# Graph network forward pass: relational means and degree-normalised convolutions

A Trainium2 kernel in raw Bass, and a series of changes to it. Each change is traced through the code, then its result is given.

The kernel sorts edges into slots, builds per-type adjacency counts, and runs graph layers whose fp32 operands are split into high and low parts for the matmuls. In `build_adjacency`, VectorE writes the one-hot buffers `is_src` and `is_dst` lot by lot, PE multiplies them into PSUM, and ScalarE copies each key's counts out; `onehots_ready`, `onehots_free`, `counted` and `copied` order these steps. In `add_means`, the sync queue loads weights and target lists, Pool gathers source rows and scatters results, PE forms per-unit sums in `ps_g` and products in `ps_y`, and ScalarE and VectorE split operands and evacuate PSUM. Within a stage, order between engines comes from explicit semaphores, and `semaphores` clears the ones it made when the stage ends.

## The inputs

The reference program's inputs, by name, type and shape:

~~~text
x: float32 [625, 768]
src: int32 [10625]
dst: int32 [10625]
edge_type_3: int32 [10625]
edge_type_34: int32 [10625]
node_type_3: int32 [625]
L0_gnn_W_rel: float32 [34, 768, 768]
L0_gnn_W_root: float32 [768, 768]
L0_gnn_b_rgcn: float32 [768]
L0_gnn_W_gcn: float32 [768, 768]
L0_gnn_b_gcn: float32 [768]
L1_gnn_W1: float32 [768, 768]
L1_gnn_b1: float32 [768]
L1_gnn_W2: float32 [768, 768]
L1_gnn_b2: float32 [768]
L2_gnn_node_emb: float32 [3, 128]
L2_gnn_w_rel1: float32 [3, 896, 896]
L2_gnn_w_root1: float32 [896, 896]
L2_gnn_b1: float32 [896]
L2_gnn_w_rel2: float32 [3, 896, 768]
L2_gnn_w_root2: float32 [896, 768]
L2_gnn_b2: float32 [768]
L2_gnn_w_rel3: float32 [3, 768, 768]
L2_gnn_w_root3: float32 [768, 768]
L2_gnn_b3: float32 [768]
L3_gnn_W: float32 [768, 768]
L3_gnn_b: float32 [768]
~~~

## The kernel

This version passes the check below. Parts that the changes do not touch are left out, as marked.

~~~python
from contextlib import ExitStack
import concourse.bass as bass
from concourse import mybir
ALU = mybir.AluOpType
ACT = mybir.ActivationFunctionType
AX_X = mybir.AxisListType.X
F32 = mybir.dt.float32
F32R = mybir.dt.float32r
F16 = mybir.dt.float16
I32 = mybir.dt.int32
U16 = mybir.dt.uint16
N = 625
NT = 5
NP = N // NT
NPC = NP + 1
NC = NT * NPC
PART = (3 * NPC, 2 * NPC)
BANK = 512
LEFT = BANK - PART[0]
E = 10625
EP = 125
EC = E // EP
SLOT = 128
EPS = 1e-5
def column(n_tile):
    return n_tile * NPC
def slots_of(keys, lot=1):
    return (E // (lot * SLOT) + keys + (lot > 1)) * lot
def semaphores(nc, tag, ctx):
    made = []
    def clear():
        nc.clear_and_free_semaphores(made)
        nc.all_engine_barrier()
    ctx.callback(clear)
    def sem(name):
        made.append(nc.alloc_semaphore(f"{tag}_{name}"))
        return made[-1]
    return sem
def sort_edges(nc, tag, src, dst, etype, keys, lot, slot_src, slot_dst, counts, lots=None, tile_of=None):
# ... lines 40 to 43 left out
    with ExitStack() as ctx:
        def sb(name, shape, dt):
            return ctx.enter_context(nc.sbuf_tensor(f"{tag}_{name}", shape, dt))
# ... lines 47 to 68 left out
        lo_i = sb("lo_i", [EP, EC], I32)
        hi = sb("hi", [EP, EC], F32)
        slot_iota = sb("slot_iota", [EP, SLOT, chunk], F16)
        tile_iota = sb("tile_iota", [EP, slots], F16)
        slot_of = sb("slot_of", [EP, EC], F16)
        loads = sb("loads", [EP, 2, EC], F16)
        is_slot = sb("is_slot", [EP, 2, SLOT, chunk], F16)
        at_slot = sb("at_slot", [EP, 2, 2, SLOT, chunk], F16)
        is_tile = sb("is_tile", [EP, 2, chunk, slots], F16)
        lots_i = sb("lots_i", [EP, keys], I32)
        ps_cnt = ctx.enter_context(nc.psum_tensor(f"{tag}_ps_cnt", [EP, 2, BANK], F32))
        ps_slot = ctx.enter_context(nc.psum_tensor(f"{tag}_ps_slot", [SLOT, 2, BANK], F32))
        loaded = sem("loaded")
# ... lines 82 to 90 left out
        def _(sp):
            for i, a in enumerate((src, dst, etype)):
                sp.dma_start(raw[:, i, :], a.rearrange("(p c) -> p c", p=EP)).then_inc(loaded, 16)
        @block.gpsimd
        def _(pool):
            nc.gpsimd.iota(key_iota[:], [[1, keys]], base=0, channel_multiplier=0,
                           allow_small_or_imprecise_dtypes=True).then_inc(consts_ready, 1)
            nc.gpsimd.iota(tile_iota[:], [[1, slots]], base=0, channel_multiplier=0,
                           allow_small_or_imprecise_dtypes=True).then_inc(consts_ready, 1)
            nc.gpsimd.memset(ones[:], 1.0).then_inc(consts_ready, 1)
            nc.gpsimd.memset(zeros[:], 0.0).then_inc(consts_ready, 1)
            nc.gpsimd.memset(lower[:], 1.0).then_inc(consts_ready, 1)
            pool.wait_ge(consts_ready, 5)
            nc.gpsimd.affine_select(out=lower[:], in_=lower[:], compare_op=ALU.is_gt, fill=0.0, base=0,
                                    pattern=[[1, EP]], channel_multiplier=-1).then_inc(consts_ready, 1)
            nc.gpsimd.iota(slot_iota[:], [[1, SLOT], [0, chunk]], base=0, channel_multiplier=0,
                           allow_small_or_imprecise_dtypes=True).then_inc(consts_ready, 1)
        @block.vector
        def _(dve):
            chain = [0]
            def then(ins):
                chain[0] += 1
                ins.then_inc(step, 1)
                dve.wait_ge(step, chain[0])
            v = nc.vector
# ... lines 116 to 168 left out
            for n in range(EC // chunk):
                if n >= 2:
                    dve.wait_ge(chunk_used, n - 1)
                at = slice(n * chunk, (n + 1) * chunk)
                def over_slots(row):
                    return row[:, at].unsqueeze(1).broadcast_to([EP, SLOT, chunk])
                if n == 0:
                    dve.wait_ge(consts_ready, 7)
                then(v.tensor_tensor(is_slot[:, n % 2], slot_iota[:], over_slots(slot_of), ALU.is_equal))
                for c in range(chunk):
                    col = n * chunk + c
                    v.tensor_scalar(is_tile[:, n % 2, c, :], tile_iota[:], hi[:, col:col + 1], None, ALU.is_equal)
                for i in range(2):
                    last = v.tensor_tensor(at_slot[:, n % 2, i], is_slot[:, n % 2], over_slots(loads[:, i, :]), ALU.mult)
                last.then_inc(chunk_ready, 1)
            dve.wait_ge(done, 1)
            then(v.tensor_scalar(slot_src[:, 0:slots], ps_slot[:, 0, 0:slots], 1.0, None, ALU.subtract))
            then(v.tensor_scalar(slot_dst[:, 0:slots], ps_slot[:, 1, 0:slots], 1.0, None, ALU.subtract))
        @block.tensor
        def _(pe):
            pe.wait_ge(consts_ready, 6)
            pe.wait_ge(counted, 1)
            nc.tensor.matmul(ps_cnt[:, 0, 0:keys], lower[:], part_cnt[:], start=True, stop=True)
            nc.tensor.matmul(ps_cnt[:, 1, 0:keys], ones[:, 0:EP], part_cnt[:], start=True, stop=True).then_inc(summed, 1)
            for n in range(EC // chunk):
                pe.wait_ge(chunk_ready, n + 1)
                for c in range(chunk):
                    for i in range(2):
                        last = nc.tensor.matmul(ps_slot[:, i, 0:slots], at_slot[:, n % 2, i, :, c], is_tile[:, n % 2, c, :],
                                                start=(n == 0 and c == 0),
                                                stop=(n == EC // chunk - 1 and c == chunk - 1))
                last.then_inc(chunk_used, 1)
            pe.wait_ge(chunk_used, EC // chunk)
            nc.tensor.nop().then_inc(done, 1)
def build_adjacency(nc, tag, keys, lot, types, slot_src, slot_dst, counts, adj, adj_all, dinv, ident):
    assert keys % 2 == 0
    with ExitStack() as ctx:
        def sb(name, shape, dt):
            return ctx.enter_context(nc.sbuf_tensor(f"{tag}_{name}", shape, dt))
        sem = semaphores(nc, tag, ctx)
        node_iota = sb("node_iota", [SLOT, NC], F16)
        is_src = sb("is_src", [SLOT, 2, lot, NP], F16)
        is_dst = sb("is_dst", [SLOT, 2, lot, NC], F16)
        zeros = sb("zeros", [SLOT, NP], F16)
        cnt = sb("cnt", [NP, keys, NC], U16)
        total = sb("total", [NP, NT, NC], F32)
        ones = sb("ones", [NP, 2], F32)
        deg = sb("deg", [NP, NT], F32)
        tmp = sb("tmp", [NP, NT], F32)
        ps = ctx.enter_context(nc.psum_tensor(f"{tag}_ps", [NP, 2, 2 * BANK], F32))
        ps_deg = ctx.enter_context(nc.psum_tensor(f"{tag}_ps_deg", [NP, NT, 2], F32))
# ... lines 220 to 231 left out
        def lot_number(i):
            return nc.s_assert_within(i, 0, lots - 1, skip_runtime_bounds_check_because="all edges fit slots_of tiles")
        block = ctx.enter_context(nc.Block())
        @block.gpsimd
        def _(pool):
            nc.gpsimd.iota(node_iota[:], [[1, NC]], base=0, channel_multiplier=0,
                           allow_small_or_imprecise_dtypes=True).then_inc(consts_ready, 1)
            nc.gpsimd.memset(zeros[:], 0.0).then_inc(consts_ready, 1)
            nc.gpsimd.memset(ones[:], 1.0).then_inc(consts_ready, 1)
        @block.vector
        def _(dve):
            chain = [0]
            def then(ins):
                chain[0] += 1
                ins.then_inc(step, 1)
                dve.wait_ge(step, chain[0])
            v = nc.vector
            dve.wait_ge(consts_ready, 3)
            first = dve.value_load(counts[0:1, 0, keys - 1:keys], min_val=0, max_val=lots - 1)
            last = dve.value_load(counts[0:1, 1, keys - 1:keys], min_val=1, max_val=lots)
            with dve.Fori(0, first + last) as n:
                i = lot_number(n)
                dve.wait_ge(onehots_free, i + 1)
                for j in range(lot):
                    at = bass.ds(lot * i + j, 1)
                    v.tensor_scalar(is_src[:, i % 2, j, :], node_iota[:, 0:NP], slot_src[:, at], None, ALU.is_equal)
                    ins = v.tensor_scalar(is_dst[:, i % 2, j, :], node_iota[:], slot_dst[:, at], None, ALU.is_equal)
                ins.then_inc(onehots_ready, 1)
            dve.wait_ge(copied, keys + 2)
            for t in range(1, types):
                before = cnt[:, 0:NT, :] if t == 1 else adj_all[:]
                then(v.tensor_tensor(adj_all[:], before, cnt[:, t * NT:(t + 1) * NT, :], ALU.add))
            for k in range(NT):
                own = adj_all[:, k, column(k):column(k) + NP]
                last = v.tensor_tensor(own, own, ident[0:NP, 0:NP], ALU.add)
            then(last)
            v.tensor_copy(total[:], adj_all[:]).then_inc(summed, 1)
            dve.wait_ge(degrees_ready, 1)
            then(v.tensor_copy(deg[:], ps_deg[:, :, 0]))
            v.reciprocal(dinv[:], deg[:]).then_inc(inverted, 1)
            dve.wait_ge(rooted, 1)
            newton_rsqrt(v, then, dinv[:], deg[:], tmp[:])
        @block.tensor
        def _(pe):
            t = nc.tensor
            pe.wait_ge(consts_ready, 3)
            t.nop().then_inc(onehots_free, 2)
            with pe.Fori(0, keys // 2) as pair:
                for b in range(2):
                    key = 2 * pair + b
                    pe.wait_ge(copied, key + 1)
                    for at in (LEFT, BANK):
                        t.matmul(ps[:, b, at:at + 2], zeros[:], zeros[:, 0:2], start=True, stop=False)
                    first = pe.value_load(counts[0:1, 0, bass.ds(key, 1)], min_val=0, max_val=lots - 1)
                    number = pe.value_load(counts[0:1, 1, bass.ds(key, 1)], min_val=1, max_val=lots)
                    with pe.Fori(first, first + number) as n:
                        i = lot_number(n)
                        pe.wait_ge(onehots_ready, i + 1)
                        for j in range(lot):
                            for h in range(2):
                                cols = slice(0, PART[0]) if h == 0 else slice(PART[0], NC)
                                at = LEFT if h == 0 else BANK
                                mm = t.matmul(ps[:, b, at:at + PART[h]], is_src[:, i % 2, j, :],
                                              is_dst[:, i % 2, j, cols], start=False, stop=False, skip_group_check=True)
                        mm.then_inc(onehots_free, 1)
                    for at in (LEFT, BANK):
                        mm = t.matmul(ps[:, b, at:at + 2], zeros[:], zeros[:, 0:2], start=False, stop=True)
                    mm.then_inc(counted, 1)
            pe.wait_ge(summed, 1)
            for d in range(NT):
                for k in range(NT):
                    last = t.matmul(ps_deg[:, d, :], total[:, k, column(d):column(d) + NP], ones[:],
                                    start=(k == 0 and d == 0), stop=(k == NT - 1 and d == NT - 1),
                                    skip_group_check=True)
            last.then_inc(degrees_ready, 1)
        @block.scalar
        def _(act):
            nc.scalar.preload_act_table(ACT.Sqrt)
            nc.scalar.nop().then_inc(copied, 2)
            with act.Fori(0, keys // 2) as pair:
                for b in range(2):
                    act.wait_ge(counted, 2 * pair + b + 1)
                    nc.scalar.copy(cnt[:, bass.ds(2 * pair + b, 1), :].rearrange("p k c -> p (k c)"),
                                   ps[:, b, LEFT:LEFT + NC]).then_inc(copied, 1)
            act.wait_ge(inverted, 1)
            nc.scalar.activation(dinv[:], dinv[:], ACT.Sqrt).then_inc(rooted, 1)
        @block.sync
        def _(sp):
            sp.wait_ge(copied, keys + 2)
            sp.dma_start(adj.rearrange("k p c -> p k c"), cnt[:]).then_inc(stored, 16)
            sp.wait_ge(stored, 16)
# ... lines 323 to 327 left out
def normalise(nc, tag, x, h, extra=None):
    width = x.shape[2]
    with ExitStack() as ctx:
        def sb(name, shape, dt):
            return ctx.enter_context(nc.sbuf_tensor(f"{tag}_{name}", shape, dt))
# ... lines 333 to 352 left out
            def _(sp):
                with nc.allow_non_contiguous_dma(reason="five node types per partition"):
                    sp.dma_start(type_i[:], types.rearrange("(k p) -> p k", p=NP)).then_inc(loaded, 16)
                sp.dma_start(emb_rows[:], emb.unsqueeze(0).broadcast_to([NP, rows, dim])).then_inc(loaded, 16)
        @block.scalar
        def _(act):
            act.wait_ge(inverted, 1)
            nc.scalar.activation(rstd[:], rstd[:], ACT.Sqrt).then_inc(rooted, 1)
        @block.vector
        def _(dve):
            chain = [0]
            def then(ins):
                chain[0] += 1
                ins.then_inc(step, 1)
                dve.wait_ge(step, chain[0])
            v = nc.vector
# ... lines 369 to 397 left out
def layer(nc, tag, h, width, out_width, bias, w_rel, relations, adj=None, w_root=None, adj_all=None, dinv=None,
# ... lines 399 to 404 left out
    with ExitStack() as ctx:
        def sb(name, shape, dt):
            return ctx.enter_context(nc.sbuf_tensor(f"{tag}_{name}", shape, dt))
# ... lines 408 to 422 left out
        ps_g = ctx.enter_context(nc.psum_tensor(f"{tag}_ps_g", [128, 2, 2 * BANK], F32))
        ps_o = ctx.enter_context(nc.psum_tensor(f"{tag}_ps_o", [128, 2, 2, BANK], F32))
# ... lines 425 to 444 left out
        def sums_before(r):
            return (fc if root else 0) + r * per
        def step_of(r):
            return r + root
        def all_nodes(cols):
            return cols.rearrange("p (k c) -> p k c", c=NPC)[:, :, 0:NP]
        block = ctx.enter_context(nc.Block())
        @block.sync
        def _(sp):
            def load_w(w, s):
                for f in range(fc):
                    if f >= ring:
                        sp.wait_ge(w_ready, s * fc + f - ring + 1)
                    elif not (isinstance(s, int) and s == 0):
                        sp.wait_ge(w_ready, s * fc - (fc - 1 - last_in(f)))
                    sp.dma_start(w_raw[:, f % ring, :], w(f)).then_inc(w_loaded[f % ring], 16)
            def last_in(place):
                return max(f for f in range(fc) if f % ring == place)
            sp.dma_start(bias_rows[:], bias.unsqueeze(0).broadcast_to([NP, out_width])).then_inc(bias_loaded, 16)
            if root:
                load_w(lambda f: w_root[f * 128:(f + 1) * 128, :], 0)
            if mean:
                with sp.Fori(0, relations) as r:
                    sp.wait_ge(a_ready, r + 1)
                    sp.dma_start(a_raw[:], adj[bass.ds(r * NT, NT), :, :].rearrange("k p c -> p k c")).then_inc(a_loaded, 16)
                    load_w(lambda f: w_rel[bass.ds(r, 1), f * 128:(f + 1) * 128, :].rearrange("a f o -> f (a o)"), step_of(r))
            elif relations:
                load_w(lambda f: w_rel[f * 128:(f + 1) * 128, :], 0)
        @block.gpsimd
        def _(pool):
            if mean:
                nc.gpsimd.memset(ones_f[:], 1.0).then_inc(ones_ready, 1)
                pool.wait_ge(ones_ready, 1)
                nc.gpsimd.tensor_copy(ones[:], ones_f[:]).then_inc(ones_ready, 1)
            elif relations:
                nc.gpsimd.tensor_copy(a[:], adj_all[:]).then_inc(a_ready, 1)
        @block.scalar
        def _(act):
            nc.scalar.preload_act_table(ACT.Copy)
            if dinv is not None:
                act.wait_ge(h_scaled, 1)
            for k in range(NT):
                nc.scalar.copy(h_hi[:, k, :], h[:, k, 0:width]).then_inc(h_hi_ready, 1)
            def chunk(s, f, to, source, uses, which, k):
                act.wait_ge(w_loaded[f % ring], 16 * (s * uses + f // ring + 1))
                if f == 0 and not (isinstance(s, int) and s == 0):
                    act.wait_ge(o_summed, s * NT)
                nc.scalar.copy(w_hi[:, f, :], w_raw[:, f % ring, :]).then_inc(w_hi_ready, 1)
                act.wait_ge(which, k)
                nc.scalar.copy(to, source).then_inc(g_hi_ready, 1)
            def uses_of(f):
                return len([g for g in range(fc) if g % ring == f % ring])
            if root:
                for f in range(fc):
                    chunk(0, f, all_nodes(g_hi[:, f, :]), all_nodes(ps_g[:, f % 2, LEFT:LEFT + NC]), uses_of(f),
                          g_summed, f + 1)
            if mean:
                nc.scalar.nop().then_inc(a_ready, 1)
                with act.Fori(0, relations) as r:
                    act.wait_ge(a_loaded, 16 * r + 16)
                    act.wait_ge(g_summed, sums_before(r))
                    nc.scalar.copy(a[:], a_raw[:]).then_inc(a_ready, 1)
                    for f in range(fc):
                        chunk(step_of(r), f, g_hi[:, f, :], scaled[:, f % 2, :], uses_of(f), g_freed, r * per + f + 3)
            elif relations:
                for f in range(fc):
                    chunk(0, f, g_hi[:, f, :], ps_g[:, f % 2, LEFT:LEFT + NC], uses_of(f), g_summed, f + 1)
        @block.vector
        def _(dve):
            v = nc.vector
            if dinv is not None:
                for k in range(NT):
                    last = v.tensor_scalar(h[:, k, 0:width], h[:, k, 0:width], dinv[:, k:k + 1], None, ALU.mult)
                last.then_inc(h_scaled, 1)
                dve.wait_ge(h_scaled, 1)
            for k in range(NT):
                dve.wait_ge(h_hi_ready, k + 1)
                v.tensor_tensor(h_lo[:, k, :], h[:, k, 0:width], h_hi[:, k, :].bitcast(F32), ALU.subtract).then_inc(h_ready, 1)
            def w_low(s, f):
                dve.wait_ge(w_hi_ready, s * fc + f + 1)
                v.tensor_tensor(w_lo[:, f, :], w_raw[:, f % ring, :], w_hi[:, f, :].bitcast(F32),
                                ALU.subtract).then_inc(w_ready, 1)
            def g_low(s, f, source, only=lambda cols: cols):
                dve.wait_ge(g_hi_ready, s * fc + f + 1)
                v.tensor_tensor(only(g_lo[:, f, :]), only(source), only(g_hi[:, f, :].bitcast(F32)),
                                ALU.subtract).then_inc(g_ready, 1)
# ... lines 531 to 643 left out
UNIT = 3
UNIT_COLS = UNIT * SLOT
TWO = 2 * SLOT
def plan_units(nc, tag, dst, types, tile_of, lots, slot_src, slot_dst, units, src_index, row_index, row_inv, targets,
               plan):
    u_max = units
    with ExitStack() as ctx:
        def sb(name, shape, dt):
            return ctx.enter_context(nc.sbuf_tensor(f"{tag}_{name}", shape, dt))
# ... lines 653 to 696 left out
        ps_cnt = ctx.enter_context(nc.psum_tensor(f"{tag}_ps_cnt", [u_max, 2, BANK], F32))
        ps_t = ctx.enter_context(nc.psum_tensor(f"{tag}_ps_t", [NP, 2, BANK], F32))
        per_bank = BANK // cols
        ps_row = ctx.enter_context(nc.psum_tensor(f"{tag}_ps_row", [SLOT, 2, BANK], F32))
        ps_x = ctx.enter_context(nc.psum_tensor(f"{tag}_ps_x", [128, 2, 256], F32))
# ... lines 702 to 723 left out
        def _(sp):
            sp.dma_start(dst_i[:], dst.rearrange("(p c) -> p c", p=EP)).then_inc(loaded, 16)
            sp.wait_ge(lists_copied, 1)
            flat = targets.rearrange("u (t s) -> (u t) s", s=SLOT)
            sp.dma_start(flat[0:128, :], list_rows[:, 0, :]).then_inc(stored, 16)
            sp.dma_start(flat[128:UNIT * u_max, :], list_rows[0:UNIT * u_max - 128, 1, :]).then_inc(stored, 16)
            sp.wait_ge(stored, 32)
        @block.gpsimd
        def _(pool):
            def iota(to, pattern, channel=0, base=0):
                nc.gpsimd.iota(to, pattern, base=base, channel_multiplier=channel,
                               allow_small_or_imprecise_dtypes=True).then_inc(consts_ready, 1)
            iota(node_iota[:], [[1, N]])
            iota(unit_iota[:], [[1, u_max]])
            iota(tile_iota[:], [[1, UNIT]])
            iota(node_num[:], [[NP, NT]], channel=1, base=1)
            iota(lane[:], [[0, 1]], channel=1, base=N)
            nc.gpsimd.memset(zeros[:], 0.0).then_inc(consts_ready, 1)
            nc.gpsimd.memset(ident[:], 0.0).then_inc(consts_ready, 1)
            pool.wait_ge(consts_ready, 7)
            nc.gpsimd.affine_select(out=ident[:], in_=ident[:], compare_op=ALU.not_equal, fill=1.0, base=0,
                                    pattern=[[-1, 128]], channel_multiplier=1).then_inc(consts_ready, 1)
            iota(slot_iota[:], [[1, SLOT], [0, u_max]])
        @block.vector
        def _(dve):
            chain = [0]
            def then(ins):
                chain[0] += 1
                ins.then_inc(step, 1)
                dve.wait_ge(step, chain[0])
            v = nc.vector
# ... lines 755 to 761 left out
            for c in range(EC):
                if c >= 4:
                    dve.wait_ge(nodes_used, c - 3)
                v.tensor_scalar(is_node[:, c % 4, :], node_iota[:], dst_f[:, c:c + 1], None,
                                ALU.is_equal).then_inc(nodes_ready, 1)
            then(v.tensor_tensor(lot_ge[:], unit_iota[:].unsqueeze(2).broadcast_to([EP, u_max, types]),
                                 lots[:].unsqueeze(1).broadcast_to([EP, u_max, types]), ALU.is_ge))
# ... lines 769 to 774 left out
            then(v.tensor_copy(type_col[:], ps_x[0:u_max, 0, 0:1]))
            v.tensor_scalar(same_type[:], type_of[0:u_max, :], type_col[:], None, ALU.is_equal).then_inc(same_ready, 1)
            dve.wait_ge(counted, 1)
            then(v.tensor_copy(cnt[:, 0:node_half[0]], ps_cnt[:, 0, 0:node_half[0]]))
# ... lines 779 to 803 left out
            for k in range(NT):
# ... lines 805 to 813 left out
                v.tensor_tensor(is_slot[:], slot_iota[:], rank_lo[:, k, :].unsqueeze(1).broadcast_to([NP, SLOT, u_max]),
                                ALU.is_equal).then_inc(rows_ready, 1)
            dve.wait_ge(rows_done, 1)
            for bank in range(2):
# ... lines 818 to 836 left out
        def _(pe):
            t = nc.tensor
            for c in range(EC):
                pe.wait_ge(nodes_ready, c + 1)
                t.matmul(ps_cnt[:, 0, 0:node_half[0]], is_unit[:, c, :], is_node[:, c % 4, 0:node_half[0]],
                         start=(c == 0), stop=(c == EC - 1))
                t.matmul(ps_cnt[:, 1, 0:node_half[1]], is_unit[:, c, :], is_node[:, c % 4, node_half[0]:N],
                         start=(c == 0), stop=(c == EC - 1)).then_inc(nodes_used, 1)
            pe.wait_ge(nodes_used, EC)
            t.nop().then_inc(counted, 1)
            pe.wait_ge(type_ready, 1)
            t.transpose(ps_x[0:u_max, 0, 0:1], type_of[0:1, :], ident[0:1, 0:1]).then_inc(type_turned, 1)
            pe.wait_ge(same_ready, 2)
            t.matmul(ps_cnt[:, 0, 0:node_half[0]], same_type[:], cnt[:, 0:node_half[0]], start=True, stop=True)
            t.matmul(ps_cnt[:, 1, 0:node_half[1]], same_type[:], cnt[:, node_half[0]:N],
                     start=True, stop=True).then_inc(type_counted, 1)
            pe.wait_ge(ranked, 1)
            for k in range(NT):
                for i, a in enumerate((rank, type_cnt)):
                    t.transpose(ps_t[:, i, k * u_max:(k + 1) * u_max], a[:, k * NP:(k + 1) * NP], ident[0:u_max, 0:u_max])
            t.transpose(ps_x[0:1, 1, 0:u_max], third[:], ident[0:u_max, 0:u_max]).then_inc(turned, 1)
            for k in range(NT):
                pe.wait_ge(rows_ready, k + 1)
                for u in range(u_max):
                    at = u % per_bank * cols
                    mm = t.matmul(ps_row[:, u // per_bank, at:at + cols], is_slot[:, :, u],
                                  load[:, u].rearrange("p a t -> p (a t)"), start=(k == 0 and u % per_bank == 0),
                                  stop=(k == NT - 1 and u in (per_bank - 1, u_max - 1)), skip_group_check=True)
                mm.then_inc(rows_used, 1)
            pe.wait_ge(rows_used, NT)
            t.nop().then_inc(rows_done, 1)
            pe.wait_ge(lists_ready, 1)
            flat = row_dst[:].rearrange("p u t -> p (u t)")
            t.transpose(ps_x[:, 0, 0:SLOT], flat[:, 0:128], ident[:])
            t.transpose(ps_x[0:UNIT * u_max - 128, 1, 0:SLOT], flat[:, 128:UNIT * u_max], ident[:]).then_inc(lists_turned, 1)
def add_means(nc, tag, units, w_rel, rows, sums, plan, src_index, slot_dst, row_index, row_inv, targets):
# ... lines 873 to 875 left out
    with ExitStack() as ctx:
        def sb(name, shape, dt):
            return ctx.enter_context(nc.sbuf_tensor(f"{tag}_{name}", shape, dt))
# ... lines 879 to 892 left out
        ps_g = ctx.enter_context(nc.psum_tensor(f"{tag}_ps_g", [128, 2, BANK], F32))
        ps_y = ctx.enter_context(nc.psum_tensor(f"{tag}_ps_y", [SLOT, UNIT, 2, BANK], F32))
# ... lines 895 to 910 left out
        waited = sem("waited")
        def count(eng):
            return eng.value_load(plan[0:1, 3, 0:1], min_val=1, max_val=units - 1)
        def unit(u):
            return nc.s_assert_within(u, 0, units - 2, skip_runtime_bounds_check_because="units - 1 bounds their number")
        def has_third(eng, u):
            return eng.value_load(plan[0:1, 1, bass.ds(u, 1)], min_val=0, max_val=1)
        def if_third(eng, third, body):
            with eng.If(third):
                body(3)
            with eng.Else():
                body(2)
        def per_bank(tiles):
            return BANK // (tiles * SLOT)
        def sums_in_bank(i, tiles):
            per = per_bank(tiles)
            return ps_g[:, i % 2, 0:per * tiles * SLOT].rearrange("p (c s) -> p c s", c=per)
        assert fc % 2 == 0
        block = ctx.enter_context(nc.Block())
        @block.sync
        def _(sp):
            def load(u, first):
                kind = sp.value_load(plan[0:1, 0, bass.ds(u, 1)], min_val=0, max_val=w_rel.shape[0] - 1)
                if not first:
                    sp.wait_ge(picked, u)
                sp.dma_start(list_now[:], targets[bass.ds(u, 1), :].broadcast_to([SLOT, UNIT_COLS])).then_inc(list_loaded, 16)
                for f in range(fc):
                    if not first:
                        sp.wait_ge(w_ready, fc * u - fc + f + 1)
                    sp.dma_start(w_raw[:, f, :], w_rel[bass.ds(kind, 1), f * 128:(f + 1) * 128, :].rearrange("a f o -> f (a o)"))\
                        .then_inc(w_loaded[f], 16)
            load(0, True)
            with sp.Fori(1, count(sp) + 1) as u:
                load(nc.s_assert_within(u, 1, units - 1, skip_runtime_bounds_check_because="as above"), False)
        @block.gpsimd
        def _(pool):
            def wait(semaphore, value):
                pool.wait_ge(semaphore, value)
                pool.sem_inc(waited, 1)
            def gather(u, n):
                nc.gpsimd.tensor_copy(src_now[:], src_index[:, bass.ds(UNIT * u, UNIT)]).then_inc(index_ready, 1)
                wait(index_ready, n)
                for j in range(UNIT):
                    nc.gpsimd.indirect_dma_start(out=e_raw[:, j, :], out_offset=None, in_=rows,
                                                 in_offset=bass.IndirectOffsetOnAxis(ap=src_now[:, j:j + 1], axis=0))\
                        .then_inc(gathered[j], 16)
            def scatter(u, n, third):
                nc.gpsimd.tensor_copy(row_now[:], row_index[:, bass.ds(UNIT * u, UNIT)]).then_inc(index_ready, 1)
                wait(index_ready, n)
                wait(y_ready, 2 * u + 4)
                def add(tiles):
                    for j in range(tiles):
                        nc.gpsimd.indirect_dma_start(out=sums, in_=y[:, j, :], in_offset=None, compute_op=ALU.add,
                                                     out_offset=bass.IndirectOffsetOnAxis(ap=row_now[:, j:j + 1], axis=0))\
                            .then_inc(scattered[j], 16)
                if_third(pool, third, add)
            def added(u, third, thirds):
                for j in range(2):
                    pool.wait_ge(scattered[j], 16 * u + 16)
# ... lines 970 to 973 left out
            def thirds_to(u):
                return pool.value_load(plan[0:1, 2, bass.ds(u, 1)], min_val=0, max_val=units)
            nc.gpsimd.nop().then_inc(y_free, 1)
            gather(0, 1)
            third = has_third(pool, 0)
# ... lines 979 to 981 left out
            with pool.Fori(1, count(pool)) as n:
# ... lines 983 to 986 left out
                added(u - 1, third_before, thirds_before)
                nc.gpsimd.nop().then_inc(y_free, 1)
                scatter(u, 2 * u + 3, third)
            end = count(pool)
# ... lines 991 to 994 left out
        def _(act):
            nc.scalar.preload_act_table(ACT.Copy)
            def split_e(u, j):
                act.wait_ge(gathered[j], 16 * u + 16)
                nc.scalar.copy(e_hi[:, j, :], e_raw[:, j, :]).then_inc(e_hi_ready, 1)
            def split_w(u, f):
                act.wait_ge(w_loaded[f], 16 * u + 16)
                nc.scalar.copy(w_hi[:, f, :], w_raw[:, f, :]).then_inc(w_hi_ready, 1)
            for j in range(UNIT):
                split_e(0, j)
            for f in range(fc):
                split_w(0, f)
            nc.scalar.nop().then_inc(y_ready, 2)
            with act.Fori(0, count(act)) as n:
                u = unit(n)
                third = has_third(act, u)
                def split_g(tiles):
                    per = per_bank(tiles)
                    for f in range(0, fc, per):
                        act.wait_ge(g_summed, fc * u + f + per)
                        nc.scalar.copy(g_hi[:, f:f + per, 0:tiles * SLOT], sums_in_bank(f // per, tiles)).then_inc(g_hi_ready, per)
                if_third(act, third, split_g)
                for f in range(fc):
                    act.wait_ge(w_used, fc * u + f + 1)
                    if f == fc - 1:
                        act.wait_ge(y_free, u + 1)
                        nc.scalar.activation(y[:, 1, :].rearrange("p (a o) -> p a o", a=2), ps_y[:, 1, :, 0:half], ACT.Copy,
                                             scale=row_inv[:, bass.ds(UNIT * u + 1, 1)]).then_inc(y_ready, 1)
                    split_w(u + 1, f)
                    if 0 < f <= UNIT:
                        split_e(u + 1, f - 1)
        @block.vector
        def _(dve):
            v = nc.vector
            def make_pick(u):
                dve.wait_ge(list_loaded, 16 * u + 16)
                for j in range(UNIT):
                    ins = v.tensor_scalar(pick[:, j, :], list_now[:], slot_dst[:, bass.ds(UNIT * u + j, 1)], None,
                                          ALU.is_equal)
                ins.then_inc(picked, 1)
            def split_e(u, j):
                dve.wait_ge(e_hi_ready, UNIT * u + j + 1)
                v.tensor_tensor(e_lo[:, j, :], e_raw[:, j, :], e_hi[:, j, :].bitcast(F32), ALU.subtract)\
                    .then_inc(e_ready, 1)
            def split_w(u, f):
                dve.wait_ge(w_hi_ready, fc * u + f + 1)
                v.tensor_tensor(w_lo[:, f, :], w_raw[:, f, :], w_hi[:, f, :].bitcast(F32), ALU.subtract)\
                    .then_inc(w_ready, 1)
            v.engine_nop().then_inc(g_ready, 2)
            make_pick(0)
            for j in range(UNIT):
                split_e(0, j)
            for f in range(fc):
                split_w(0, f)
            with dve.Fori(0, count(dve)) as n:
                u = unit(n)
                third = has_third(dve, u)
                def split_g(tiles):
                    per = per_bank(tiles)
                    for f in range(0, fc, per):
                        dve.wait_ge(g_hi_ready, fc * u + f + per)
                        at = slice(0, tiles * SLOT)
                        v.tensor_tensor(g_lo[:, f:f + per, at], sums_in_bank(f // per, tiles),
                                        g_hi[:, f:f + per, at].bitcast(F32), ALU.subtract).then_inc(g_ready, per)
                def take_y(tiles):
                    dve.wait_ge(w_used, fc * u + fc)
                    dve.wait_ge(y_free, u + 1)
                    for j in range(0, tiles, 2):
                        ins = v.tensor_scalar(y[:, j, :].rearrange("p (a o) -> p a o", a=2), ps_y[:, j, :, 0:half],
                                              row_inv[:, bass.ds(UNIT * u + j, 1)], None, ALU.mult)
                    ins.then_inc(y_ready, 1)
                if_third(dve, third, split_g)
                make_pick(u + 1)
                for f in range(fc):
                    if f == fc - 1:
                        if_third(dve, third, take_y)
                    split_w(u + 1, f)
                    if 0 < f <= UNIT:
                        split_e(u + 1, f - 1)
        @block.tensor
        def _(pe):
            t = nc.tensor
            with pe.Fori(0, count(pe)) as n:
                u = unit(n)
                third = has_third(pe, u)
                def sums_and_products(tiles):
                    cols = tiles * SLOT
                    pe.wait_ge(picked, u + 1)
                    pe.wait_ge(e_ready, UNIT * u + UNIT)
                    per = per_bank(tiles)
                    for f in range(fc):
                        if f % per == 0:
                            pe.wait_ge(g_ready, fc * u + max(f - per, 0) + 2)
                        sums = sums_in_bank(f // per, tiles)[:, f % per, :]
                        for j in range(UNIT):
                            for part, e in enumerate((e_hi, e_lo)):
                                mm = t.matmul(sums, e[:, j, f * 128:(f + 1) * 128], pick[:, j, 0:cols],
                                              start=(j == 0 and part == 0), stop=(j == UNIT - 1 and part == 1))
                        if f % per == per - 1:
                            mm.then_inc(g_summed, per)
                    pe.wait_ge(y_ready, 2 * u + 2)
                    for f in range(fc):
                        pe.wait_ge(g_ready, fc * u + f + 3)
                        pe.wait_ge(w_ready, fc * u + f + 1)
                        for j in range(tiles):
                            at = slice(j * SLOT, (j + 1) * SLOT)
                            for g, w in ((g_hi, w_hi), (g_hi, w_lo), (g_lo, w_hi)):
                                for o in range(2):
                                    mm = t.matmul(ps_y[:, j, o, 0:half], g[:, f, at], w[:, f, o * half:(o + 1) * half],
                                                  start=(f == 0 and g is g_hi and w is w_hi),
                                                  stop=(f == fc - 1 and g is g_lo))
                        mm.then_inc(w_used, 1)
                if_third(pe, third, sums_and_products)
def store_rows(nc, tag, rows, to, zero_from=None):
    width = rows.shape[2]
    with ExitStack() as ctx:
        sem = semaphores(nc, tag, ctx)
        zeros = ctx.enter_context(nc.sbuf_tensor(f"{tag}_zeros", [SLOT, width], F32))
# ... lines 1113 to 1116 left out
        def _(dve):
            nc.vector.memset(zeros[:], 0.0).then_inc(cleared, 1)
        @block.sync
        def _(sp):
            sp.dma_start(to[0:N, :].rearrange("(k p) f -> p k f", p=NP), rows).then_inc(stored, 16)
            sp.wait_ge(stored, 16)
            if to.shape[0] > N:
                sp.wait_ge(cleared, 1)
                sp.dma_start(to[N:N + SLOT, :], zeros[:]).then_inc(stored, 16)
                sp.wait_ge(stored, 32)
# ... lines 1127 to 1132 left out
        def _(sp):
            sp.dma_start(rows, source[0:N, :].rearrange("(k p) f -> p k f", p=NP)).then_inc(loaded, 16)
            sp.wait_ge(loaded, 16)
def setup(nc, x_dram, x, ident):
    with ExitStack() as ctx:
        x_loaded = ctx.enter_context(nc.semaphore("x_loaded"))
        ident_cleared = ctx.enter_context(nc.semaphore("ident_cleared"))
        block = ctx.enter_context(nc.Block())
        @block.sync
        def _(sp):
            sp.dma_start(x[:], x_dram.rearrange("(k p) f -> p k f", p=NP)).then_inc(x_loaded, 16)
            sp.wait_ge(x_loaded, 16)
        @block.gpsimd
        def _(pool):
            nc.gpsimd.memset(ident[:], 0.0).then_inc(ident_cleared, 1)
            pool.wait_ge(ident_cleared, 1)
            nc.gpsimd.affine_select(out=ident[:], in_=ident[:], compare_op=ALU.not_equal, fill=1.0, base=0,
                                    pattern=[[-1, 128]], channel_multiplier=1)
def gnn_kernel(nc, d, out):
# ... lines 1152 to 1158 left out
    adj2 = nc.dram_tensor("adj2", (keys2, NP, NC), U16, kind="Internal").ap()
    targets = nc.dram_tensor("targets", (units, UNIT_COLS), F32, kind="Internal").ap()
    rows0 = nc.dram_tensor("rows0", (N, dim), F32, kind="Internal").ap()
    sums0 = nc.dram_tensor("sums0", (N + SLOT, dim), F32, kind="Internal").ap()
    with ExitStack() as ctx:
        x = ctx.enter_context(nc.sbuf_tensor("x_rows", [NP, NT, dim], F32))
        h = ctx.enter_context(nc.sbuf_tensor("h_rows", [NP, NT, wide], F32))
        ident = ctx.enter_context(nc.sbuf_tensor("ident", [128, 128], F32))
        adj_all = ctx.enter_context(nc.sbuf_tensor("adj_all", [NP, NT, NC], U16))
        dinv = ctx.enter_context(nc.sbuf_tensor("dinv", [NP, NT], F32))
        setup(nc, d["x"], x, ident)
        with ExitStack() as part:
            def sb(name, shape, dt):
                return part.enter_context(nc.sbuf_tensor(name, shape, dt))
# ... lines 1173 to 1177 left out
        def gcn(tag, w, b, **how):
            layer(nc, tag, h, dim, dim, d[b], d[w], 1, adj_all=adj_all, dinv=dinv, **how)
# ... lines 1180 to 1183 left out
        with ExitStack() as part:
            def sb(name, shape, dt):
                return part.enter_context(nc.sbuf_tensor(name, shape, dt))
# ... lines 1187 to 1192 left out
            with ExitStack() as early:
                counts = early.enter_context(nc.sbuf_tensor("s0_counts", [1, 2, types0], I32))
                lots = early.enter_context(nc.sbuf_tensor("s0_lots", [EP, types0], F32))
                tile_of = early.enter_context(nc.sbuf_tensor("s0_tile_of", [EP, EC], F32))
# ... lines 1197 to 1213 left out
        stored = ctx.enter_context(nc.semaphore("out_stored"))
        with nc.Block() as block:
            @block.sync
            def _(sp):
                sp.dma_start(out.rearrange("(k p) f -> p k f", p=NP), x[:]).then_inc(stored, 16)
                sp.wait_ge(stored, 16)
_INS = ["x", "src", "dst", "edge_type_3", "edge_type_34", "node_type_3", "L0_gnn_W_rel", "L0_gnn_W_root",
# ... lines 1221 to 1223 left out
def kernel(**inputs):
# ... lines 1225 to 1230 left out
    for name in _INS:
        a = _np.ascontiguousarray(inputs[name])
        arrays[f"in_{name}"] = a
        aps[name] = nc.dram_tensor(f"in_{name}", a.shape, _mybir.dt.from_np(a.dtype), kind="ExternalInput").ap()
    out = nc.dram_tensor("out_0", arrays["in_x"].shape, F32, kind="ExternalOutput").ap()
# ... lines 1236 to 1239 left out
~~~

## The check

Each version is built for the chip and then run in the instruction-level simulator with its race detector on. The run must end, and the outputs must be finite and agree with the reference within bounds. A version can fail by a data race (a PSUM bank conflict among them), a semaphore race, a deadlock, NaN or inf, wrong values, a read of memory that it has not written, or a refusal by the build. The simulator fills memory that was never written with NaN and refuses most reads of bytes that still belong to an earlier tile.

## Change 1, to the kernel above

~~~diff
--- before.py
+++ after.py
@@ -207,8 +207,9 @@
             return ctx.enter_context(nc.sbuf_tensor(f"{tag}_{name}", shape, dt))
         sem = semaphores(nc, tag, ctx)
         node_iota = sb("node_iota", [SLOT, NC], F16)
-        is_src = sb("is_src", [SLOT, 2, lot, NP], F16)
-        is_dst = sb("is_dst", [SLOT, 2, lot, NC], F16)
+        ring = 4
+        is_src = sb("is_src", [SLOT, ring, lot, NP], F16)
+        is_dst = sb("is_dst", [SLOT, ring, lot, NC], F16)
         zeros = sb("zeros", [SLOT, NP], F16)
         cnt = sb("cnt", [NP, keys, NC], U16)
         total = sb("total", [NP, NT, NC], F32)
@@ -254,8 +255,8 @@
                 dve.wait_ge(onehots_free, i + 1)
                 for j in range(lot):
                     at = bass.ds(lot * i + j, 1)
-                    v.tensor_scalar(is_src[:, i % 2, j, :], node_iota[:, 0:NP], slot_src[:, at], None, ALU.is_equal)
-                    ins = v.tensor_scalar(is_dst[:, i % 2, j, :], node_iota[:], slot_dst[:, at], None, ALU.is_equal)
+                    v.tensor_scalar(is_src[:, i % ring, j, :], node_iota[:, 0:NP], slot_src[:, at], None, ALU.is_equal)
+                    ins = v.tensor_scalar(is_dst[:, i % ring, j, :], node_iota[:], slot_dst[:, at], None, ALU.is_equal)
                 ins.then_inc(onehots_ready, 1)
             dve.wait_ge(copied, keys + 2)
             for t in range(1, types):
@@ -275,7 +276,7 @@
         def _(pe):
             t = nc.tensor
             pe.wait_ge(consts_ready, 3)
-            t.nop().then_inc(onehots_free, 2)
+            t.nop().then_inc(onehots_free, ring)
             with pe.Fori(0, keys // 2) as pair:
                 for b in range(2):
                     key = 2 * pair + b
@@ -291,8 +292,8 @@
                             for h in range(2):
                                 cols = slice(0, PART[0]) if h == 0 else slice(PART[0], NC)
                                 at = LEFT if h == 0 else BANK
-                                mm = t.matmul(ps[:, b, at:at + PART[h]], is_src[:, i % 2, j, :],
-                                              is_dst[:, i % 2, j, cols], start=False, stop=False, skip_group_check=True)
+                                mm = t.matmul(ps[:, b, at:at + PART[h]], is_src[:, i % ring, j, :],
+                                              is_dst[:, i % ring, j, cols], start=False, stop=False, skip_group_check=True)
                         mm.then_inc(onehots_free, 1)
                     for at in (LEFT, BANK):
                         mm = t.matmul(ps[:, b, at:at + 2], zeros[:], zeros[:, 0:2], start=False, stop=True)
@@ -924,8 +925,11 @@
             return BANK // (tiles * SLOT)
         def sums_in_bank(i, tiles):
             per = per_bank(tiles)
-            return ps_g[:, i % 2, 0:per * tiles * SLOT].rearrange("p (c s) -> p c s", c=per)
-        assert fc % 2 == 0
+            bank = ps_y[:, 2, 0, :] if is_spare(i, tiles) else ps_g[:, i % 2, :]
+            return bank[:, 0:per * tiles * SLOT].rearrange("p (c s) -> p c s", c=per)
+        def is_spare(i, tiles):
+            return tiles == 2 and i == 2
+        assert fc % 2 == 0 and fc <= 3 * per_bank(2)
         block = ctx.enter_context(nc.Block())
         @block.sync
         def _(sp):
@@ -1002,7 +1006,7 @@
                 nc.scalar.copy(w_hi[:, f, :], w_raw[:, f, :]).then_inc(w_hi_ready, 1)
             for j in range(UNIT):
                 split_e(0, j)
-            for f in range(fc):
+            for f in range(fc - 1):
                 split_w(0, f)
             nc.scalar.nop().then_inc(y_ready, 2)
             with act.Fori(0, count(act)) as n:
@@ -1013,6 +1017,8 @@
                     for f in range(0, fc, per):
                         act.wait_ge(g_summed, fc * u + f + per)
                         nc.scalar.copy(g_hi[:, f:f + per, 0:tiles * SLOT], sums_in_bank(f // per, tiles)).then_inc(g_hi_ready, per)
+                        if f == 0:
+                            split_w(u, fc - 1)
                 if_third(act, third, split_g)
                 for f in range(fc):
                     act.wait_ge(w_used, fc * u + f + 1)
@@ -1020,7 +1026,8 @@
                         act.wait_ge(y_free, u + 1)
                         nc.scalar.activation(y[:, 1, :].rearrange("p (a o) -> p a o", a=2), ps_y[:, 1, :, 0:half], ACT.Copy,
                                              scale=row_inv[:, bass.ds(UNIT * u + 1, 1)]).then_inc(y_ready, 1)
-                    split_w(u + 1, f)
+                    else:
+                        split_w(u + 1, f)
                     if 0 < f <= UNIT:
                         split_e(u + 1, f - 1)
         @block.vector
@@ -1044,7 +1051,7 @@
             make_pick(0)
             for j in range(UNIT):
                 split_e(0, j)
-            for f in range(fc):
+            for f in range(fc - 1):
                 split_w(0, f)
             with dve.Fori(0, count(dve)) as n:
                 u = unit(n)
@@ -1056,6 +1063,8 @@
                         at = slice(0, tiles * SLOT)
                         v.tensor_tensor(g_lo[:, f:f + per, at], sums_in_bank(f // per, tiles),
                                         g_hi[:, f:f + per, at].bitcast(F32), ALU.subtract).then_inc(g_ready, per)
+                        if f == 0:
+                            split_w(u, fc - 1)
                 def take_y(tiles):
                     dve.wait_ge(w_used, fc * u + fc)
                     dve.wait_ge(y_free, u + 1)
@@ -1065,12 +1074,11 @@
                     ins.then_inc(y_ready, 1)
                 if_third(dve, third, split_g)
                 make_pick(u + 1)
-                for f in range(fc):
-                    if f == fc - 1:
-                        if_third(dve, third, take_y)
+                for f in range(fc - 1):
                     split_w(u + 1, f)
                     if 0 < f <= UNIT:
                         split_e(u + 1, f - 1)
+                if_third(dve, third, take_y)
         @block.tensor
         def _(pe):
             t = nc.tensor
@@ -1083,7 +1091,9 @@
                     pe.wait_ge(e_ready, UNIT * u + UNIT)
                     per = per_bank(tiles)
                     for f in range(fc):
-                        if f % per == 0:
+                        if f % per == 0 and is_spare(f // per, tiles):
+                            pe.wait_ge(y_ready, 2 * u + 2)
+                        elif f % per == 0:
                             pe.wait_ge(g_ready, fc * u + max(f - per, 0) + 2)
                         sums = sums_in_bank(f // per, tiles)[:, f % per, :]
                         for j in range(UNIT):
~~~

The change gives `is_src` and `is_dst` four slots with four initial `onehots_free` credits, places a two-tile unit's third group of sums in `ps_y[:, 2, 0, :]`, and moves the last `split_w` of each unit into `split_g`. Two things are to be checked: whether every `w_raw[:, fc - 1]` load has completed before the block ends, and whether `take_y` has read `ps_y[:, 2]` before those sums overwrite it.

Let C be `count(sp)`. `load(0, True)` and `sp.Fori(1, count(sp) + 1)` issue one load of `w_raw[:, fc - 1]` for each of the units 0 to C, adding 16 * (C + 1) to `w_loaded[fc - 1]`. The last load is issued once `w_ready` reaches fc * C, which unit C - 1's splits supply. The wait on the semaphore stands in ScalarE's `split_w`. `else: split_w(u + 1, f)` now runs only for f below fc - 1, and `split_w(u, fc - 1)` inside `split_g` runs for u = 0 to C - 1, so the largest wait is 16 * C. Unit C's load has no waiter. The Trainium skill's DMA page makes the full completion increment the sign that data has landed, so `clear()` can reset the semaphore before the last 16 arrive.

A two-tile unit's group 2 starts at f = 4 behind `pe.wait_ge(y_ready, 2 * u + 2)`. The nop gives 2 and each finished unit 2, one from `take_y`, so that place holds. The four slots match four credits. The clear of `w_loaded[fc - 1]` remains unordered.

Verdict: it fails with a semaphore race.

Result: the version failed with a semaphore race.

~~~text
SemaphoreRace: Pool (I-3940) clears semaphore 108:l0_means_w_loaded5 from 560 to 0 but is not ordered after these increments of it, which may then land after it:
  SP (I-2920) (incremented it to 560)
~~~

## Change 2, to the kernel above

~~~diff
--- before.py
+++ after.py
@@ -72,7 +72,7 @@
         tile_iota = sb("tile_iota", [EP, slots], F16)
         slot_of = sb("slot_of", [EP, EC], F16)
         loads = sb("loads", [EP, 2, EC], F16)
-        is_slot = sb("is_slot", [EP, 2, SLOT, chunk], F16)
+        is_slot = sb("is_slot", [EP, SLOT, chunk], F16)
         at_slot = sb("at_slot", [EP, 2, 2, SLOT, chunk], F16)
         is_tile = sb("is_tile", [EP, 2, chunk, slots], F16)
         lots_i = sb("lots_i", [EP, keys], I32)
@@ -174,12 +174,12 @@
                     return row[:, at].unsqueeze(1).broadcast_to([EP, SLOT, chunk])
                 if n == 0:
                     dve.wait_ge(consts_ready, 7)
-                then(v.tensor_tensor(is_slot[:, n % 2], slot_iota[:], over_slots(slot_of), ALU.is_equal))
+                then(v.tensor_tensor(is_slot[:], slot_iota[:], over_slots(slot_of), ALU.is_equal))
                 for c in range(chunk):
                     col = n * chunk + c
                     v.tensor_scalar(is_tile[:, n % 2, c, :], tile_iota[:], hi[:, col:col + 1], None, ALU.is_equal)
                 for i in range(2):
-                    last = v.tensor_tensor(at_slot[:, n % 2, i], is_slot[:, n % 2], over_slots(loads[:, i, :]), ALU.mult)
+                    last = v.tensor_tensor(at_slot[:, n % 2, i], is_slot[:], over_slots(loads[:, i, :]), ALU.mult)
                 last.then_inc(chunk_ready, 1)
             dve.wait_ge(done, 1)
             then(v.tensor_scalar(slot_src[:, 0:slots], ps_slot[:, 0, 0:slots], 1.0, None, ALU.subtract))
~~~

The change reduces `is_slot` in `sort_edges` from two halves alternating by chunk to one buffer that every chunk rewrites. Two things are to be checked: whether both `ALU.mult` instructions of a chunk have read `is_slot` before the next chunk's `ALU.is_equal` overwrites it, and whether the matmuls depend only on `at_slot` and `is_tile`, whose halves remain guarded by `chunk_used`.

In chunk 0, VectorE issues one `ALU.is_equal` into `is_slot`, `chunk` instructions into `is_tile`, and two `ALU.mult` instructions that read all of `is_slot`. `then(...)` wraps only the first: it raises `step` and waits for it, before either mult is issued. The second mult raises `chunk_ready`, and PE is the one that waits on that. At n = 1 the guard `if n >= 2` is skipped, and this loop awaits `consts_ready` only at n = 0. Chunk 1's `ALU.is_equal` thus follows the mults with no wait between them, and it now rewrites the bytes they read instead of the other half. The Trainium skill's VectorE page calls the drain between two ops a start-to-start gap and no data-visibility fence; queue order alone leaves the write unsynchronized with the read.

The matmuls take `at_slot[:, n % 2, i, :, c]` and `is_tile[:, n % 2, c, :]`. Chunk n rewrites those halves after `chunk_used` reaches n - 1, which the last matmul of chunk n - 2 supplies. That place holds, but `is_slot` is already raced over at chunk 1.

Verdict: it fails with a data race.

Result: the version failed with a data race.

~~~text
RaceCondition: Single-core race (core 0)
WRITE(s2_sort_is_slot) without proper synchronization with prior op READ(s2_sort_is_slot) which is DVE instruction #53, but this WRITE is only synchronized with DVE instructions through #34.
Prior Instruction I-181 : DVE TensorTensor out=[dt.float16@s2_sort_at_slot_set+2176:[[8704, 125], [1, 2176]]] in=[dt.float16@s2_sort_is_slot_set:[[2176, 125], [1, 2176]], dt.float16@s2_sort_loads_set+85:[[170, 125], [0, 128], [1, 17]]] op=AluOpType.mult  update:S[s2_sort_chunk_ready]++1
Current Instruction I-182 : DVE TensorTensor out=[dt.float16@s2_sort_is_slot_set:[[2176, 125], [1, 2176]]] in=[dt.float16@s2_sort_slot_iota_set:[[2176, 125], [1, 2176]], dt.float16@s2_sort_slot_of_set+17:[[85, 125], [0, 128], [1, 17]]] op=AluOpType.is_equal  update:S[s2_sort_step]++1
~~~

## Change 3, to the kernel above

~~~diff
--- before.py
+++ after.py
@@ -207,8 +207,9 @@
             return ctx.enter_context(nc.sbuf_tensor(f"{tag}_{name}", shape, dt))
         sem = semaphores(nc, tag, ctx)
         node_iota = sb("node_iota", [SLOT, NC], F16)
-        is_src = sb("is_src", [SLOT, 2, lot, NP], F16)
-        is_dst = sb("is_dst", [SLOT, 2, lot, NC], F16)
+        ring = 4
+        is_src = sb("is_src", [SLOT, ring, lot, NP], F16)
+        is_dst = sb("is_dst", [SLOT, ring, lot, NC], F16)
         zeros = sb("zeros", [SLOT, NP], F16)
         cnt = sb("cnt", [NP, keys, NC], U16)
         total = sb("total", [NP, NT, NC], F32)
@@ -254,8 +255,8 @@
                 dve.wait_ge(onehots_free, i + 1)
                 for j in range(lot):
                     at = bass.ds(lot * i + j, 1)
-                    v.tensor_scalar(is_src[:, i % 2, j, :], node_iota[:, 0:NP], slot_src[:, at], None, ALU.is_equal)
-                    ins = v.tensor_scalar(is_dst[:, i % 2, j, :], node_iota[:], slot_dst[:, at], None, ALU.is_equal)
+                    v.tensor_scalar(is_src[:, i % ring, j, :], node_iota[:, 0:NP], slot_src[:, at], None, ALU.is_equal)
+                    ins = v.tensor_scalar(is_dst[:, i % ring, j, :], node_iota[:], slot_dst[:, at], None, ALU.is_equal)
                 ins.then_inc(onehots_ready, 1)
             dve.wait_ge(copied, keys + 2)
             for t in range(1, types):
@@ -291,8 +292,8 @@
                             for h in range(2):
                                 cols = slice(0, PART[0]) if h == 0 else slice(PART[0], NC)
                                 at = LEFT if h == 0 else BANK
-                                mm = t.matmul(ps[:, b, at:at + PART[h]], is_src[:, i % 2, j, :],
-                                              is_dst[:, i % 2, j, cols], start=False, stop=False, skip_group_check=True)
+                                mm = t.matmul(ps[:, b, at:at + PART[h]], is_src[:, i % ring, j, :],
+                                              is_dst[:, i % ring, j, cols], start=False, stop=False, skip_group_check=True)
                         mm.then_inc(onehots_free, 1)
                     for at in (LEFT, BANK):
                         mm = t.matmul(ps[:, b, at:at + 2], zeros[:], zeros[:, 0:2], start=False, stop=True)
~~~

The change gives `is_src` and `is_dst` four slots and indexes them by `i % ring` in the vector and tensor blocks, leaving the initial `onehots_free` increment at 2. Two things are to be checked: whether the vector and tensor blocks address the same slot for each lot, and whether `onehots_free` keeps the vector block from rewriting a slot before its matmuls have read it.

`ring` is 4, and both blocks take the lot from `lot_number(n)`. VectorE writes `is_src[:, i % ring, j, :]` and `is_dst[:, i % ring, j, :]`; the matmuls read the same `i % ring`. Lots 0 to 3 go to slots 0 to 3, and lot 4 returns to slot 0. The last `is_dst` instruction of a lot raises `onehots_ready`, and PE waits for `i + 1` before the lot's first matmul. The two blocks address one slot per lot, and it is filled before it is read.

The nop gives `onehots_free` 2, and the last matmul of each lot adds 1; matmuls complete in program order, so that increment covers all reads of the lot. `dve.wait_ge(onehots_free, i + 1)` therefore needs i - 1 finished lots, namely 0 to i - 2. Slot `i % ring` was last read for lot i - 4, two lots older than the wait demands. Lots 2 and 3 enter slots that no matmul has read. Lot i needs lot i - 2, whose one-hots are already announced, so neither side waits in a circle.

Verdict: it passes the check.

Result: the version passed the check.

## Change 4, on top of change 3

~~~diff
--- before.py
+++ after.py
@@ -255,8 +255,8 @@
                 dve.wait_ge(onehots_free, i + 1)
                 for j in range(lot):
                     at = bass.ds(lot * i + j, 1)
-                    v.tensor_scalar(is_src[:, i % ring, j, :], node_iota[:, 0:NP], slot_src[:, at], None, ALU.is_equal)
-                    ins = v.tensor_scalar(is_dst[:, i % ring, j, :], node_iota[:], slot_dst[:, at], None, ALU.is_equal)
+                    v.tensor_scalar(is_src[:, i % 2, j, :], node_iota[:, 0:NP], slot_src[:, at], None, ALU.is_equal)
+                    ins = v.tensor_scalar(is_dst[:, i % 2, j, :], node_iota[:], slot_dst[:, at], None, ALU.is_equal)
                 ins.then_inc(onehots_ready, 1)
             dve.wait_ge(copied, keys + 2)
             for t in range(1, types):
@@ -925,8 +925,11 @@
             return BANK // (tiles * SLOT)
         def sums_in_bank(i, tiles):
             per = per_bank(tiles)
-            return ps_g[:, i % 2, 0:per * tiles * SLOT].rearrange("p (c s) -> p c s", c=per)
-        assert fc % 2 == 0
+            bank = ps_y[:, 2, 0, :] if is_spare(i, tiles) else ps_g[:, i % 2, :]
+            return bank[:, 0:per * tiles * SLOT].rearrange("p (c s) -> p c s", c=per)
+        def is_spare(i, tiles):
+            return tiles == 2 and i == 2
+        assert fc % 2 == 0 and fc <= 3 * per_bank(2)
         block = ctx.enter_context(nc.Block())
         @block.sync
         def _(sp):
@@ -941,8 +944,10 @@
                     sp.dma_start(w_raw[:, f, :], w_rel[bass.ds(kind, 1), f * 128:(f + 1) * 128, :].rearrange("a f o -> f (a o)"))\
                         .then_inc(w_loaded[f], 16)
             load(0, True)
-            with sp.Fori(1, count(sp) + 1) as u:
+            end = count(sp)
+            with sp.Fori(1, end + 1) as u:
                 load(nc.s_assert_within(u, 1, units - 1, skip_runtime_bounds_check_because="as above"), False)
+            sp.wait_ge(w_loaded[fc - 1], 16 * end + 16)
         @block.gpsimd
         def _(pool):
             def wait(semaphore, value):
@@ -1003,7 +1008,7 @@
                 nc.scalar.copy(w_hi[:, f, :], w_raw[:, f, :]).then_inc(w_hi_ready, 1)
             for j in range(UNIT):
                 split_e(0, j)
-            for f in range(fc):
+            for f in range(fc - 1):
                 split_w(0, f)
             nc.scalar.nop().then_inc(y_ready, 2)
             with act.Fori(0, count(act)) as n:
@@ -1014,6 +1019,8 @@
                     for f in range(0, fc, per):
                         act.wait_ge(g_summed, fc * u + f + per)
                         nc.scalar.copy(g_hi[:, f:f + per, 0:tiles * SLOT], sums_in_bank(f // per, tiles)).then_inc(g_hi_ready, per)
+                        if f == 0:
+                            split_w(u, fc - 1)
                 if_third(act, third, split_g)
                 for f in range(fc):
                     act.wait_ge(w_used, fc * u + f + 1)
@@ -1021,7 +1028,8 @@
                         act.wait_ge(y_free, u + 1)
                         nc.scalar.activation(y[:, 1, :].rearrange("p (a o) -> p a o", a=2), ps_y[:, 1, :, 0:half], ACT.Copy,
                                              scale=row_inv[:, bass.ds(UNIT * u + 1, 1)]).then_inc(y_ready, 1)
-                    split_w(u + 1, f)
+                    else:
+                        split_w(u + 1, f)
                     if 0 < f <= UNIT:
                         split_e(u + 1, f - 1)
         @block.vector
@@ -1045,7 +1053,7 @@
             make_pick(0)
             for j in range(UNIT):
                 split_e(0, j)
-            for f in range(fc):
+            for f in range(fc - 1):
                 split_w(0, f)
             with dve.Fori(0, count(dve)) as n:
                 u = unit(n)
@@ -1057,6 +1065,8 @@
                         at = slice(0, tiles * SLOT)
                         v.tensor_tensor(g_lo[:, f:f + per, at], sums_in_bank(f // per, tiles),
                                         g_hi[:, f:f + per, at].bitcast(F32), ALU.subtract).then_inc(g_ready, per)
+                        if f == 0:
+                            split_w(u, fc - 1)
                 def take_y(tiles):
                     dve.wait_ge(w_used, fc * u + fc)
                     dve.wait_ge(y_free, u + 1)
@@ -1066,12 +1076,11 @@
                     ins.then_inc(y_ready, 1)
                 if_third(dve, third, split_g)
                 make_pick(u + 1)
-                for f in range(fc):
-                    if f == fc - 1:
-                        if_third(dve, third, take_y)
+                for f in range(fc - 1):
                     split_w(u + 1, f)
                     if 0 < f <= UNIT:
                         split_e(u + 1, f - 1)
+                if_third(dve, third, take_y)
         @block.tensor
         def _(pe):
             t = nc.tensor
@@ -1084,7 +1093,9 @@
                     pe.wait_ge(e_ready, UNIT * u + UNIT)
                     per = per_bank(tiles)
                     for f in range(fc):
-                        if f % per == 0:
+                        if f % per == 0 and is_spare(f // per, tiles):
+                            pe.wait_ge(y_ready, 2 * u + 2)
+                        elif f % per == 0:
                             pe.wait_ge(g_ready, fc * u + max(f - per, 0) + 2)
                         sums = sums_in_bank(f // per, tiles)[:, f % per, :]
                         for j in range(UNIT):
~~~

The change makes the vector block index `is_src` and `is_dst` by `i % 2`, and in `add_means` adds a spare sums bank in `ps_y`, a later last `split_w`, and a closing wait on `w_loaded[fc - 1]`. Two things are to be checked: whether sums enter `ps_y[:, 2, 0, :]` only after `take_y` has read it, and whether each lot's matmuls read the slot written for that lot.

`take_y` reads `ps_y[:, 2]` in a three-tile unit and then raises `y_ready`; ScalarE's activation raises it once more. With the nop's 2, the count before unit u's products can reach 2u + 2 only when both increments of unit u - 1 are in. `pe.wait_ge(y_ready, 2 * u + 2)` stands before group 2 of a two-tile unit, so its sums enter `ps_y[:, 2, 0, :]` after that read. This place holds.

VectorE now writes lot i into slot `i % 2`, while the matmuls read `i % ring` with `ring` = 4. Lots 0 and 1 agree in slots 0 and 1. For lot 2, VectorE waits for `onehots_free` >= 3; two credits come from the nop and the third from lot 0's matmuls, so rewriting slot 0 is ordered. Then `onehots_ready` reaches 3 and PE reads `is_src[:, 2, 0, :]`. VectorE's index takes only the values 0 and 1, so slot 2 is never filled. Its bytes still belong to an earlier tensor, and the simulator refuses the read; a chip would multiply leftover data into the counts.

Verdict: it reads memory that it has not written, or goes out of bounds.

Result: the version read memory that it had not written, or went out of bounds.

~~~text
RuntimeError: Attempt to read data for sbuf tensor s2_build_is_src (id: 46) accessed memory that's potentially conflicting with
  - s2_sort_key (line 46, 
~~~

## Change 5, on top of change 3

~~~diff
--- before.py
+++ after.py
@@ -276,7 +276,7 @@
         def _(pe):
             t = nc.tensor
             pe.wait_ge(consts_ready, 3)
-            t.nop().then_inc(onehots_free, 2)
+            t.nop().then_inc(onehots_free, ring)
             with pe.Fori(0, keys // 2) as pair:
                 for b in range(2):
                     key = 2 * pair + b
~~~

The change raises the initial `onehots_free` increment from 2 to `ring`, so the vector block may prepare up to four lots ahead of the matmuls. Two things are to be checked: whether a slot of `is_src` and `is_dst` is rewritten only after the matmuls of the lot four earlier have read it, and whether both blocks walk the lots in the same unbroken order across keys.

The nop now adds `ring` = 4 to `onehots_free`, and each lot's last matmul adds 1. VectorE waits for `i + 1` before lot i, so beyond the four credits it needs i - 3 finished lots, namely 0 to i - 4. Slot `i % ring` was last used by lot i - 4. Lots 0 to 3 pass on the initial credits and enter four distinct unused slots; lot 4 needs a count of 5, which lot 0 supplies. Matmuls complete in program order, so the increment on a lot's last `mm` stands behind all of that lot's reads. The rewrite is ordered with no slot to spare.

PE takes keys in order as `2 * pair + b` and walks `first` to `first + number`, with `number` at least 1. VectorE walks from 0 to `first + last`, read from the same `counts` at key `keys - 1`, which is where PE's last range ends. `slots_of` leaves room for one extra lot per key, as whole lots per key need, and the kernel above already passes with one credit per lot along this same walk, so no lot is multiplied for two keys. PE returns one credit per lot, in the order in which VectorE fills them, and the count stands for the oldest lots.

Verdict: it passes the check.

Result: the version passed the check.

## Change 6, to the kernel above

~~~diff
--- before.py
+++ after.py
@@ -924,8 +924,11 @@
             return BANK // (tiles * SLOT)
         def sums_in_bank(i, tiles):
             per = per_bank(tiles)
-            return ps_g[:, i % 2, 0:per * tiles * SLOT].rearrange("p (c s) -> p c s", c=per)
-        assert fc % 2 == 0
+            bank = ps_y[:, 2, 0, :] if is_spare(i, tiles) else ps_g[:, i % 2, :]
+            return bank[:, 0:per * tiles * SLOT].rearrange("p (c s) -> p c s", c=per)
+        def is_spare(i, tiles):
+            return tiles == 2 and i == 2
+        assert fc % 2 == 0 and fc <= 3 * per_bank(2)
         block = ctx.enter_context(nc.Block())
         @block.sync
         def _(sp):
@@ -940,8 +943,10 @@
                     sp.dma_start(w_raw[:, f, :], w_rel[bass.ds(kind, 1), f * 128:(f + 1) * 128, :].rearrange("a f o -> f (a o)"))\
                         .then_inc(w_loaded[f], 16)
             load(0, True)
-            with sp.Fori(1, count(sp) + 1) as u:
+            end = count(sp)
+            with sp.Fori(1, end + 1) as u:
                 load(nc.s_assert_within(u, 1, units - 1, skip_runtime_bounds_check_because="as above"), False)
+            sp.wait_ge(w_loaded[fc - 1], 16 * end + 16)
         @block.gpsimd
         def _(pool):
             def wait(semaphore, value):
~~~

The change places a two-tile unit's third group of sums in `ps_y[:, 2, 0, :]` and ends the sync block of `add_means` with a wait on `w_loaded[fc - 1]`. Two things are to be checked: whether the existing `g_ready` wait orders those sums after the previous unit's `take_y` has read `ps_y[:, 2]`, and whether `16 * end + 16` equals the total that the loads add to `w_loaded[fc - 1]`.

In a three-tile unit `take_y` steps j over 0 and 2, so VectorE is the reader of `ps_y[:, 2]`. In a two-tile unit u, `per_bank(2)` is 2 and group 2 begins at f = 4, where PE waits for `g_ready` >= fc * u + 4. The `engine_nop` gave 2 and earlier units fc each, so the last 2 come from unit u's first `g_lo` instruction. VectorE issues that after unit u - 1's `take_y`, with `split_w(u, fc - 1)` between them, and the Trainium skill's PSUM page makes its queue strict FIFO. Its increment fires when that later instruction completes, so the reads precede the sums. Products of a two-tile unit use j = 0 and 1 only, and the next unit's first sums wait until all fc splits of unit u are counted, so the spare bank is read before it is reused.

`load(0, True)` adds 16 to `w_loaded[fc - 1]`, and the loop from 1 to `end` adds 16 per unit. The total is 16 * (end + 1), which is `16 * end + 16`. The closing wait is reachable and covers every load counted there.

Verdict: it passes the check.

Result: the version passed the check.

## Change 7, on top of change 5

~~~diff
--- before.py
+++ after.py
@@ -255,8 +255,8 @@
                 dve.wait_ge(onehots_free, i + 1)
                 for j in range(lot):
                     at = bass.ds(lot * i + j, 1)
-                    v.tensor_scalar(is_src[:, i % ring, j, :], node_iota[:, 0:NP], slot_src[:, at], None, ALU.is_equal)
-                    ins = v.tensor_scalar(is_dst[:, i % ring, j, :], node_iota[:], slot_dst[:, at], None, ALU.is_equal)
+                    v.tensor_scalar(is_src[:, i % 2, j, :], node_iota[:, 0:NP], slot_src[:, at], None, ALU.is_equal)
+                    ins = v.tensor_scalar(is_dst[:, i % 2, j, :], node_iota[:], slot_dst[:, at], None, ALU.is_equal)
                 ins.then_inc(onehots_ready, 1)
             dve.wait_ge(copied, keys + 2)
             for t in range(1, types):
~~~

The change makes the vector block of `build_adjacency` write `is_src` and `is_dst` at `i % 2`, while the matmuls keep `i % ring` and the initial `onehots_free` increment stays `ring`. Two things are to be checked: whether the `onehots_free` credits keep the vector block from rewriting a slot still in use, and whether every slot the matmuls read has been written for that lot.

The nop gives `onehots_free` 4. VectorE's lots 0, 1, 2 and 3 wait for 1, 2, 3 and 4, and all pass on these credits with no matmul finished. The write index is now `i % 2`, so lot 2 writes `is_src[:, 0, 0, :]`, the bytes that lot 0 was written into. PE reads lot 0 at `0 % ring`, which is also slot 0. Lot 0's last matmul raises `onehots_free` to 5, and VectorE first asks for 5 at lot 4. Nothing orders lot 2's write after lot 0's matmuls: four credits are spent on two slots. The write races with the read of `is_src`, and on a chip lot 0 could be multiplied with lot 2's one-hots.

PE reads lot 2 at slot 2, while `i % 2` yields only 0 and 1, so slots 2 and 3 are read without being written. This second fault is met later. PE's lot 2 waits for `onehots_ready` >= 3, which comes from VectorE's last instruction of lot 2, after the racing first write of that lot.

Verdict: it fails with a data race.

Result: the version failed with a data race.

~~~text
RaceCondition: Single-core race (core 0)
WRITE(s2_build_is_src) without proper synchronization with prior op READ(s2_build_is_src) which is PE instruction #176, but this WRITE is only synchronized with PE instructions through #172.
Prior Instruction I-690 :  PE Matmult out=[dt.float32@s2_build_ps_set+512:[[2048, 125], [1, 252]]] in=[dt.float16@s2_build_is_dst_set:R[PE_tmp_688][[7560, 128], [1, 252]], dt.float16@s2_build_is_src_set:R[PE_tmp_681][[1500, 128], [1, 125]]] start_tensor_calc=False stop_tensor_calc=False tile_size=(128, 128) tile_position=(0, 0) 
[cut]
~~~
